# Splitting the last edge chunk of the second layer into four groups across gather, features, messages and sums

A Trainium2 kernel in raw Bass, reviewed for correctness before it was run.

## The reference

~~~python
import numpy as np
import jax
import jax.numpy as jnp
def _softmax(x, axis=-1):
    return jax.nn.softmax(x, axis=axis)
def _gelu(x):
    return jax.nn.gelu(x, approximate=True)
def _silu(x):
    return jax.nn.silu(x)
def _sigmoid(x):
    return jax.nn.sigmoid(x)
def _layernorm(x, axis=-1, eps=1e-05):
    m = jnp.mean(x, axis=axis, keepdims=True)
    v = jnp.var(x, axis=axis, keepdims=True)
    return (x - m) / jnp.sqrt(v + eps)
def _scatter_add(tgt, idx, src, axis=0):
    return tgt.at[idx].add(src)
def _segment_sum(src, seg, n):
    return jax.ops.segment_sum(src, seg, n)
kernel_name = 'mk_gnn_resnorm_d2_gnn_r8_540b69'
def setup_inputs(seed: int=0):
    np.random.seed(seed)
    _w = jnp.asarray
    def _rec_inputs():
        import jax
        import jax.numpy as jnp
        _gk = jax.random.key(seed)
        x = -0.0001079 + 1 * jax.random.normal(jax.random.fold_in(_gk, 1), (12500, 32), jnp.float32)
        _s = jax.random.randint(jax.random.fold_in(_gk, 2), (100000,), 0, 12500, jnp.int32)
        _d = jax.random.randint(jax.random.fold_in(_gk, 3), (100000,), 0, 12500, jnp.int32)
        _loop = jnp.arange(12500, dtype=jnp.int32)
        src = jnp.concatenate([_s, _d, _loop])
        dst = jnp.concatenate([_d, _s, _loop])
        _o = jnp.argsort(dst, stable=True)
        src = src[_o]
        dst = dst[_o]
        edge_attr_32 = 0.000216709 + 1.00012 * jax.random.normal(jax.random.fold_in(_gk, 11), (212500, 32), jnp.float32)
        edge_attr_4 = 0.000714719 + 1.00021 * jax.random.normal(jax.random.fold_in(_gk, 12), (212500, 4), jnp.float32)
        return (x, src, dst, edge_attr_32, edge_attr_4)
    x, src, dst, edge_attr_32, edge_attr_4 = _rec_inputs()
    def _L0_gnn_setup():
        import jax, jax.numpy as jnp
        import numpy as np
        NUM_NODES = 12500
        EMB_DIM = 32
        NUM_EDGES = 200000
        key = jax.random.key(seed)
        k1, k2 = jax.random.split(key)
        edge_index = jax.random.randint(k1, (2, NUM_EDGES), 0, NUM_NODES, dtype=jnp.int64)
        embedding_weight = jax.random.normal(k2, (NUM_NODES, EMB_DIM), dtype=jnp.float32)
        return {'edge_index': edge_index, 'embedding_weight': embedding_weight}
    _L0_gnn_all = _L0_gnn_setup()
    _L0_gnn_in = {k: v for k, v in _L0_gnn_all.items() if k in ()}
    del _L0_gnn_all
    def _L1_gnn_setup():
        import jax, jax.numpy as jnp
        import numpy as np
        MUL = 8
        N_NODES = 12500
        N_EDGES = 100000
        EDGE_DIM = 32
        MLP_DIM = 64
        W_NUMEL = 4 * MUL * MUL
        ALPHA = 0.25
        C110 = 1.0 / np.sqrt(3.0)
        SI_SCALE = 1.0 / np.sqrt(MUL)
        key = jax.random.key(seed)
        ks = jax.random.split(key, 10)
        node_attr = jax.random.normal(ks[0], (N_NODES, 4 * MUL), dtype=jnp.float32)
        edge_index = jax.random.randint(ks[1], (2, N_EDGES), 0, N_NODES, dtype=jnp.int64)
        edge_sh = jax.random.normal(ks[2], (N_EDGES, 4), dtype=jnp.float32)
        edge_feat = jax.random.normal(ks[3], (N_EDGES, EDGE_DIM), dtype=jnp.float32)
        W1 = jax.random.normal(ks[4], (EDGE_DIM, MLP_DIM), dtype=jnp.float32) / np.sqrt(EDGE_DIM)
        b1 = jnp.zeros((MLP_DIM,), dtype=jnp.float32)
        W2 = jax.random.normal(ks[5], (MLP_DIM, W_NUMEL), dtype=jnp.float32) / np.sqrt(MLP_DIM)
        b2 = jnp.zeros((W_NUMEL,), dtype=jnp.float32)
        si_w0 = jax.random.normal(ks[6], (MUL, MUL), dtype=jnp.float32)
        si_w1 = jax.random.normal(ks[7], (MUL, MUL), dtype=jnp.float32)
        return {'node_attr': node_attr, 'edge_index': edge_index, 'edge_sh': edge_sh, 'edge_feat': edge_feat, 'W1': W1, 'b1': b1, 'W2': W2, 'b2': b2, 'si_w0': si_w0, 'si_w1': si_w1}
    _L1_gnn_all = _L1_gnn_setup()
    _L1_gnn_in = {k: v for k, v in _L1_gnn_all.items() if k in ('W1', 'b1', 'W2', 'b2', 'si_w0', 'si_w1')}
    del _L1_gnn_all
    return {'x': x, 'src': src, 'dst': dst, 'edge_attr_32': edge_attr_32, 'edge_attr_4': edge_attr_4, 'L1_gnn_W1': _L1_gnn_in['W1'], 'L1_gnn_b1': _L1_gnn_in['b1'], 'L1_gnn_W2': _L1_gnn_in['W2'], 'L1_gnn_b2': _L1_gnn_in['b2'], 'L1_gnn_si_w0': _L1_gnn_in['si_w0'], 'L1_gnn_si_w1': _L1_gnn_in['si_w1']}
def reference(x, src, dst, edge_attr_32, edge_attr_4, L1_gnn_W1, L1_gnn_b1, L1_gnn_W2, L1_gnn_b2, L1_gnn_si_w0, L1_gnn_si_w1):
    import jax
    import jax.numpy as jnp
    def _L0_gnn_ref(edge_index, embedding_weight):
        import jax, jax.numpy as jnp
        import numpy as np
        NUM_NODES = 12500
        EMB_DIM = 32
        NUM_EDGES = 200000
        row, col = (edge_index[0], edge_index[1])
        n = embedding_weight.shape[0]
        ones = jnp.ones(row.shape[0], dtype=embedding_weight.dtype)
        deg = jax.ops.segment_sum(ones, col, num_segments=n)
        deg_inv_sqrt = jnp.where(deg > 0, jax.lax.rsqrt(jnp.maximum(deg, 1.0)), 0.0)
        norm = deg_inv_sqrt[row] * deg_inv_sqrt[col]
        msgs = embedding_weight[row] * norm[:, None]
        out = jax.ops.segment_sum(msgs, col, num_segments=n)
        return out
    def _L1_gnn_ref(node_attr, edge_index, edge_sh, edge_feat, W1, b1, W2, b2, si_w0, si_w1):
        import jax, jax.numpy as jnp
        import numpy as np
        MUL = 8
        N_NODES = 12500
        N_EDGES = 100000
        EDGE_DIM = 32
        MLP_DIM = 64
        W_NUMEL = 4 * MUL * MUL
        ALPHA = 0.25
        C110 = 1.0 / np.sqrt(3.0)
        SI_SCALE = 1.0 / np.sqrt(MUL)
        n = node_attr.shape[0]
        e = edge_sh.shape[0]
        h = jax.nn.relu(edge_feat @ W1 + b1)
        w = (h @ W2 + b2).reshape(e, 4, MUL, MUL)
        w_000, w_011, w_101, w_110 = (w[:, 0], w[:, 1], w[:, 2], w[:, 3])
        s = node_attr[:, :MUL]
        v = node_attr[:, MUL:].reshape(n, MUL, 3)
        src, dst = (edge_index[0], edge_index[1])
        s_e = s[src]
        v_e = v[src]
        sh0 = edge_sh[:, 0]
        sh1 = edge_sh[:, 1:4]
        m0 = ALPHA * (jnp.einsum('ei,eio->eo', s_e * sh0[:, None], w_000) + C110 * jnp.einsum('eim,em,eio->eo', v_e, sh1, w_110))
        m1 = ALPHA * (jnp.einsum('ei,em,eio->eom', s_e, sh1, w_011) + jnp.einsum('eim,eio->eom', v_e * sh0[:, None, None], w_101))
        out0 = jax.ops.segment_sum(m0, dst, num_segments=n)
        out1 = jax.ops.segment_sum(m1.reshape(e, MUL * 3), dst, num_segments=n).reshape(n, MUL, 3)
        out0 = out0 + SI_SCALE * (s @ si_w0)
        out1 = out1 + SI_SCALE * jnp.einsum('nim,io->nom', v, si_w1)
        return jnp.concatenate([out0, out1.reshape(n, MUL * 3)], axis=-1)
    edge_index = jnp.stack([src, dst])
    x = _layernorm(x + _L0_gnn_ref(edge_index, x), axis=-1)
    x = _layernorm(x + _L1_gnn_ref(x, edge_index, edge_attr_4, edge_attr_32, L1_gnn_W1, L1_gnn_b1, L1_gnn_W2, L1_gnn_b2, L1_gnn_si_w0, L1_gnn_si_w1), axis=-1)
    return x
_drawn_inputs = setup_inputs
def setup_inputs(seed=0):
    import zlib
    import numpy as np
    out = dict(_drawn_inputs(seed))
    spreads = {'L1_gnn_b1': (0.0, 0.1), 'L1_gnn_b2': (0.0, 0.1)}
    factors = {}
    for name, (base, spread) in spreads.items():
        noise = np.random.default_rng([zlib.crc32(name.encode()), seed]).standard_normal(out[name].shape)
        drawn = base * np.exp(spread * noise) if base else spread * noise
        out[name] = jnp.asarray(drawn.astype(out[name].dtype))
    for name, factor in factors.items():
        out[name] = (out[name] * factor).astype(out[name].dtype)
    return out
~~~

## The kernel before

This version passed the check below.

Parts that the change does not touch are left out, as marked.

~~~python
import math
from contextlib import ExitStack
import concourse.bass as bass
from concourse import mybir
F32 = mybir.dt.float32
BF16 = mybir.dt.bfloat16
F16 = mybir.dt.float16
I32 = mybir.dt.int32
ALU = mybir.AluOpType
ACT = mybir.ActivationFunctionType
AX_X = mybir.AxisListType.X
RMAX = bass.bass_isa.ReduceOp.max
P = 128
TPG = 4
GPC = 4
TPC = TPG * GPC
SPC = 2
TPS = TPC // SPC
SW = 76
TWIN = 11
UT = 11
QUARTERS = 4
QUARTER = TPC // QUARTERS
UPP = 8
DVE_TILES = (5,)
CPP = 5
UW = 104
D3 = 96
RANGES = 3
HR = 33
HB = 14
KR = 5
OHS = P + 2
LR = 15
GB = 14
SLACK = 40
WIDE = 512
D = 32
MUL = 8
HID = 64
WN = 4 * MUL * MUL
DM = 8 * MUL
ALPHA = 0.25
C110 = 1.0 / 3.0 ** 0.5
SI_SCALE = 1.0 / MUL ** 0.5
EPS = 1e-5
def gnn_program(nc, x_d, src_d, dst_d, first_d, efT_d, sh_d, w1_d, b1_d, w2_d, si_d, out_d):
    n_out = out_d.shape[0]
    NPAD = x_d.shape[0]
    NP = NPAD // P
    CHUNKS = src_d.shape[0]
    TILES = CHUNKS * TPC
    GROUPS = CHUNKS * GPC
    WIDES = -(-(n_out + SW) // WIDE)
    SUMW = WIDES * WIDE
    NC = P
    SKIPS = -(-NP * D // WIDE)
    PAIRS = CHUNKS // 2
    PT = CPP * TPC + UPP * UT
    PATTERNS = -(-TILES // PT)
    U = PATTERNS * UPP
    DT = U * UT
    CG = (TILES - DT) // TPC
    LAST = TILES - UPP * UT
    REGULAR = (PATTERNS - 1) * PT
    RW = HR * TWIN
    LW = -(-RANGES * RW // 4) * 4
    RISE = n_out / CHUNKS
    NG = NP // GB
    HBS = NP // HB
    SPLITS = 2
    SC = NP // SPLITS
    SHARES = UT - 1
    HPC = GPC // 2
# ... lines 75 to 85 left out
    SRC_LOADS = sum(1 + (unit_tile(n * UPP) % TPC != 0) + ((unit_tile(n * UPP) + UPP * UT) % TPC != 0)
# ... lines 87 to 118 left out
    with ctx:
        def sb(name, shape, dt=F32):
            return ctx.enter_context(nc.sbuf_tensor(name, shape, dt))
        def sem(name):
            return ctx.enter_context(nc.semaphore(name))
        y_d = nc.dram_tensor("scaled_x_table", (NPAD, D), F32).ap()
        x1_d = nc.dram_tensor("x1_table", (NPAD, D), F32).ap()
        x_sb = sb("x_sb", [P, NP, D])
        CW = HR * RANGES * P // 2
# ... lines 128 to 233 left out
        ps = ctx.enter_context(nc.psum_tensor("ps", [P, 8, 512], F32))
# ... lines 235 to 269 left out
        s_degree = sem("s_degree")
        s_root = sem("s_root")
        s_w2x = sem("s_w2x")
        s_table = [sem("s_y_table"), sem("s_x1_table")]
        s_idx = [[sem(f"s_idx{l}_{k}") for k in range(2)] for l in range(2)]
        s_begun = [sem(f"s_begun{l}") for l in range(2)]
        s_scaled = sem("s_scaled")
        s_din = sem("s_din")
        s_src = sem("s_src")
        s_key = sem("s_key")
        s_member = sem("s_member")
        s_tile_at = sem("s_tile_at")
        s_pos = sem("s_pos")
        s_pads = sem("s_pads")
        s_dsb = sem("s_dsb")
        s_place = sem("s_place")
        s_placed = sem("s_placed")
        s_far = sem("s_far")
        s_high_part = sem("s_high_part")
        s_mid_part = sem("s_mid_part")
        s_mlane = sem("s_mlane")
        s_shp = sem("s_shp")
        s_low_part = sem("s_low_part")
        s_rest = sem("s_rest")
        s_ohlow = sem("s_ohlow")
        s_spread = sem("s_spread")
        s_count = sem("s_count")
        s_evict = sem("s_evict")
        s_evict_d = sem("s_evict_d")
        s_apply = sem("s_apply")
        s_dense = sem("s_dense")
        s_dacc = sem("s_dacc")
        s_blank = sem("s_blank")
        s_ohs = sem("s_ohs")
        s_pace = sem("s_pace")
        s_turned = sem("s_turned")
        s_turnedc = sem("s_turnedc")
        s_piece = sem("s_piece")
        s_pick = sem("s_pick")
        s_xrow = sem("s_xrow")
        s_edge = [sem(f"s_edge{k}") for k in range(2)]
        s_g = [[sem(f"s_g{l}_{k}") for k in range(2)] for l in range(2)]
        s_oh = [sem(f"s_oh{l}") for l in range(2)]
# ... lines 313 to 348 left out
        def _(sp):
# ... lines 350 to 356 left out
            sp.dma_start(unit_first[:, 0:U - UPP].rearrange("o (n v) -> o n v", v=UPP),
                         first_row[0][:, :, 0::UT],
                         allow_slow_non_contiguous=True).then_inc(s_din, 16)
            sp.dma_start(unit_first[:, U - UPP:U], first_row[1][:, 0::UT],
                         allow_slow_non_contiguous=True).then_inc(s_din, 16)
            for n in range(PATTERNS):
                to = dsrc[:, n * UPP * UT:(n + 1) * UPP * UT]
# ... lines 364 to 382 left out
            def load_indices(layer, n):
                k = n % 2
                if n >= 2:
                    sp.wait_ge(s_g[layer][k], 16 * TPC * (n // 2))
                elif layer == 1:
                    sp.wait_ge(s_g[0][k], 16 * TPC * ((CG + 1 - k) // 2))
                if layer == 0:
                    for v in range(SPC):
# ... lines 391 to 402 left out
            def load_edges(n):
                k = n % 2
                if n >= 2:
                    sp.wait_ge(s_msg, 2 * (n - 1))
                sp.dma_start(efT[k][:], efT_d[n]).then_inc(s_edge[k], 16)
                sp.dma_start(sh[k][:], sh_d[n]).then_inc(s_edge[k], 16)
# ... lines 409 to 436 left out
        def _(pool):
# ... lines 438 to 467 left out
            for v, (cols, base, pattern) in enumerate(((slice(0, MUL), 3 * MUL, [[-1, MUL]]),
# ... lines 469 to 473 left out
                pool.affine_select(out=places[:, cols], in_=places[:, cols], compare_op=ALU.not_equal, fill=1.0,
                                   base=-DM - base, pattern=pattern, channel_multiplier=1).then_inc(s_places, 1)
            def gather(layer, k, i, rows, table):
                loads = SPC if layer == 0 else 1
                pool.wait_ge(s_idx[layer][k], 16 * loads * i + 16 * loads)
                if not isinstance(i, int) or i:
                    if layer == 0:
                        pool.wait_ge(s_sum[0], 2 * i + k - 1)
                    else:
                        pool.wait_ge(s_ft, 2 * (2 * i + k - 1))
                        pool.wait_ge(s_scal, 2 * (2 * i + k - 1))
                elif layer == 0:
                    pool.wait_ge(s_table[0], 16 * SPLITS)
                else:
                    pool.wait_ge(s_sum[0], CG)
                    pool.wait_ge(s_table[1], 16 * NG)
                pool.sem_inc(s_begun[layer], 1)
                for t in range(TPC):
                    if layer == 0 and t % QUARTER == 0 and (not isinstance(i, int) or i):
                        pool.wait_ge(s_pace, QUARTERS * (2 * i + k - 2) + t // QUARTER + 1)
                        pool.sem_inc(s_begun[0], 1)
                    tile = t if layer == 0 else tile_of(t)
                    pool.indirect_dma_start(
                        rows[k][:, t, :], None, table,
                        bass.IndirectOffsetOnAxis(ap=idx[k][:, tile:tile + 1], axis=0),
                    ).then_inc(s_g[layer][k], 16)
            for layer, rows, source, pairs in ((0, xg, y_d, CG // 2), (1, xg, x1_d, PAIRS)):
                for k in range(2):
                    gather(layer, k, 0, rows, source)
                with pool.Fori(1, pairs) as i:
                    for k in range(2):
                        gather(layer, k, i, rows, source)
                if layer == 0:
                    gather(0, 0, CG // 2, rows, source)
        @block.scalar
        def _(act):
            def clear_sums(layer):
                act.activation(sumT[layer], zero_b[0:sumT[layer].shape[0], 0:1].to_broadcast([sumT[layer].shape[0], SUMW]),
                               ACT.Copy).then_inc(s_zero, 1)
            act.wait_ge(s_bounds, 2)
            for v, places_of in enumerate((rel_tile, rel_b[:])):
                act.wait_ge(s_rel, v + 1)
                above, below = (stage[:, (2 * v + j) * (TILES // 2):(2 * v + j + 1) * (TILES // 2)].bitcast(BF16)
                                for j in range(2))
                act.activation(above, places_of, ACT.Relu, bias=bounds[:, v:v + 1],
                               accum_out=span[:, 2 * v:2 * v + 1]).then_inc(s_offsets, 1)
                act.activation(below, places_of, ACT.Relu, scale=-1.0,
                               accum_out=span[:, 2 * v + 1:2 * v + 2]).then_inc(s_offsets, 1)
            act.wait_ge(s_pool_c, 15)
            act.wait_ge(s_near, 1)
            clear_sums(0)
            act.wait_ge(s_maxdeg, 1)
            act.activation(root[:], root[:], ACT.Sqrt).then_inc(s_root, 1)
            act.wait_ge(s_degree, 1)
            act.wait_ge(s_scaled, SPLITS)
            act.activation(table[:, :, 0:D], blocks, ACT.Copy).then_inc(s_high_part, 1)
            def middle_part():
                act.wait_ge(s_rest, 1)
                act.activation(table[:, :, D:2 * D], blocks, ACT.Copy).then_inc(s_mid_part, 1)
            def evict(u, t):
                i = u * UT + t
# ... lines 535 to 540 left out
                act.activation(counts[u % 2][:, :, t * TWIN:(t + 1) * TWIN].rearrange("p (r h) w -> p r h w", r=RANGES),
                               ps_ring[i % 2].rearrange("p r (h w) -> p r h w", w=TWIN),
                               ACT.Copy).then_inc(s_evict, 1)
            def take_rows(u):
                act.wait_ge(s_apply, u + 1)
                if u >= 1:
                    act.wait_ge(s_placed, u)
                    act.wait_ge(s_dsb, u)
                act.activation(rows_u[:], ps_dense, ACT.Copy).then_inc(s_dsb, 1)
            def deviations(layer, g):
                cut = slice(g * GB, (g + 1) * GB)
                act.wait_ge(s_var[layer], g + 1)
                act.activation(std[:, cut], var[:, cut], ACT.Sqrt, bias=eps[:], scale=1.0 / D).then_inc(s_std[layer], 1)
            def all_deviations(layer):
                act.wait_ge(s_last[layer], 1)
# ... lines 556 to 571 left out
            for q in range(SKIPS):
                parts_of = skip_pieces(q)
                act.wait_ge(s_xt, q + 1)
                act.activation(x1T[q % 2][0:parts_of[-1][1], 0:P * len(parts_of)], ps_xt[0:parts_of[-1][1], 0:P * len(parts_of)],
                               ACT.Copy).then_inc(s_xtc, 1)
                act.wait_ge(s_si, q + 1)
                if q == 0:
                    act.wait_ge(s_table[1], 16 * NG)
                a, b = parts_of[0][0], sum(parts_of[-1])
                act.activation(x_flat[:, a:b], ps_si[:, 0:b - a], ACT.Copy).then_inc(s_sic, 1)
            def rectify(q):
                act.wait_ge(s_h, q + 1)
                if q >= 2:
                    act.wait_ge(s_w, 2 * (q - 1))
                act.activation(hT[q % 2][:], ps_h2, ACT.Relu, bias=b1[:]).then_inc(s_relu, 1)
            def scalars(n):
                k = n % 2
                act.wait_ge(s_g[1][k], 16 * TPC * (n // 2 + 1))
                if n >= 2:
                    act.wait_ge(s_prod, 2 * GPC * (n - 1))
                act.activation(feat[k][:, :, 0::2, :], xg[k][:, :, 0:MUL].unsqueeze(2).to_broadcast([P, TPC, 2, MUL]),
                               ACT.Copy).then_inc(s_scal, 1)
                act.activation(vec[k][:].rearrange("p t m i -> p t i m"),
                               xg[k][:, :, MUL:D].rearrange("p t (i m) -> p t i m", m=3), ACT.Copy).then_inc(s_scal, 1)
            act.wait_ge(s_win, 128)
            act.wait_ge(s_w2x, 11)
            act.wait_ge(s_b2, 9)
            late = {n + 3: g for n, g in rows_at.items()}
            for n in range(CHUNKS):
                rectify(HPC * n)
                scalars(n)
                rectify(HPC * n + 1)
                if n in late:
                    deviations(1, late[n])
            all_deviations(1)
        @block.tensor
        def _(pe):
            ohhi_v = ohhi[:, 0:NP * TPC].rearrange("p (c t) -> p c t", t=TPC)
            ohlo_v = ohlo[:, 0:NC * TPC].rearrange("p (c t) -> p c t", t=TPC)
            ohhi_w = ohhi[:, 2048:2048 + NP * TPC].rearrange("p (c t) -> p c t", t=TPC)
            ohlo_w = ohlo[:, 2048:2048 + NC * TPC].rearrange("p (c t) -> p c t", t=TPC)
            pe.wait_ge(s_pool_c, 15)
            for n in range(CHUNKS):
                if n % 4 == 0:
                    pe.wait_ge(s_toh, n // 4 + 1)
                mm = pe.matmul(ps_count, ones_at[:, CHUNKS - n:2 * CHUNKS - n],
                               oht[:, n // 4 % 4, n % 4].rearrange("p w t -> p (w t)"),
                               start=(n == 0), stop=(n == CHUNKS - 1))
                if n % 4 == 3:
                    mm.then_inc(s_tmm, 1)
            pe.wait_ge(s_near, 1)
            all_near = pe.value_load(near[0:1, 0:1], min_val=0, max_val=1)
            pe.matmul(ps_deg, zero_b[:], zero_b[:, 0:NP], start=True, stop=False)
            with pe.If(all_near == 1):
# ... lines 626 to 631 left out
            with pe.Else():
                with pe.Fori(0, PAIRS) as i:
                    for k, (a, b) in enumerate(((ohhi_v, ohlo_v), (ohhi_w, ohlo_w))):
# ... lines 635 to 637 left out
                        mm.then_inc(s_dmm, 1)
            pe.matmul(ps_deg, zero_b[:], zero_b[:, 0:NP], start=False, stop=True).then_inc(s_degree, 1)
            pe.wait_ge(s_maxdeg, 1)
            pe.wait_ge(s_tile_at, 2)
            pe.transpose(ps_pos, node_at, ident[0:U, 0:U]).then_inc(s_tile_at, 1)
            chunks_in, units_in, groups_out = [0], [0], [0]
            def wait_sums_bank():
                if chunks_in[0]:
                    pe.wait_ge(s_acc[0], SPC * chunks_in[0])
                if units_in[0]:
                    pe.wait_ge(s_dacc, units_in[0])
                if groups_out[0]:
                    pe.wait_ge(s_ld[0], groups_out[0])
            def window_sums(n):
                k = n % 2
                pe.wait_ge(s_g[0][k], 16 * TPC * (n // 2 + 1))
                pe.wait_ge(s_oh[0], n + 1)
                wait_sums_bank()
                chunks_in[0] += 1
                for t in range(TPC):
                    mm = pe.matmul(ps_sum[0][:, t // TPS, :], xg[k][:, t, :], oh[0][k][:, t, :],
                                   start=(t % TPS == 0), stop=(t % TPS == TPS - 1))
                mm.then_inc(s_sum[0], 1)
            def message_sums(n, tiles=range(TPS)):
                k = n % 2
                if tiles[0] == 0:
                    pe.wait_ge(s_msg, 2 * n + 2)
                    pe.wait_ge(s_oh[1], n + 1)
                    if n >= 1:
                        pe.wait_ge(s_acc[1], SPC * n)
                for t in tiles:
                    mm = pe.matmul(ps_pair, msg[k][:, SPC * t:SPC * (t + 1), :].rearrange("p s f -> p (s f)"), oh[1][k][:, t::TPS, :],
                                   start=(t == 0), stop=(t == TPS - 1))
                if tiles[-1] == TPS - 1:
                    mm.then_inc(s_sum[1], 1)
            def wide_sums(layer, rows, n, landed):
                HALVES = TPC // 2
                with pe.Fori(0, WIDES) as v:
                    if layer == 0:
                        pe.wait_ge(*landed)
                    else:
                        pe.wait_ge(s_msg, 2 * n + 2)
                    for m in range(HALVES):
                        pe.wait_ge(s_woh[layer], n * (WIDES * HALVES) + v * HALVES + m + 1)
                        for t in range(2):
                            row = 2 * m + t if layer == 0 else slot_of(2 * m + t)
                            mm = pe.matmul(ps_wide[layer], rows[:, row, :], wide_oh[layer][:, t, :],
                                           start=(m == 0 and t == 0), stop=(m == HALVES - 1 and t == 1))
# ... lines 686 to 729 left out
            def place_unit(u):
# ... lines 731 to 733 left out
                units_in[0] += 1
                pe.matmul(ps_unit, rows_u[:], place_u[:], start=True, stop=True).then_inc(s_placed, 1)
            def turn(u):
                for t in range(UT):
# ... lines 738 to 748 left out
            def pick_rows(tile):
                pe.wait_ge(s_ohs, tile * 2 + 3)
                pe.matmul(ps_low, ohlow[:, 0, 0:P], ident_b[:], start=True, stop=True).then_inc(s_turned, 1)
                pe.wait_ge(s_turnedc, tile + 1)
                for j in range(HBS):
# ... lines 754 to 807 left out
            def hidden_pair(n, k, m, edges, first):
# ... lines 809 to 812 left out
                pe.matmul(ps_h2, w1[:, 2 * m:2 * m + 2, :].rearrange("p g h -> p (g h)"), efT[k][:],
                          start=True, stop=True).then_inc(s_h, 1)
            def weights(n, j, first=False):
                if not first:
                    pe.wait_ge(s_prod, 2 * (GPC * n + j - 1))
                for v in range(2):
                    pe.matmul(ps_bank[j % 2][v], ones_b[:],
# ... lines 820 to 828 left out
            def chunk(n, k, edges, at, sums, pieces=1):
                hidden_pair(n, k, 0, edges, at == 0)
                weights(n, 0, at == 0)
                weights(n, 1, at == 0)
                hidden_pair(n, k, 1, edges, False)
                if at and pieces == 2:
                    sums(n - 1, range(0, TPS // 2))
                weights(n, 2)
                weights(n, 3)
                if at and pieces == 2:
                    sums(n - 1, range(TPS // 2, TPS))
                elif at:
                    sums(n - 1)
            with pe.If(all_near == 1):
                for n in range(CHUNKS):
                    chunk(n, n % 2, 32 * (n // 2) + 32, n,
                          message_sums, 2)
                    if n in rows_at:
                        sums_to_rows(1, rows_at[n], n - 1, 0, range(0, GB // 2))
                    if n - 1 in rows_at:
                        sums_to_rows(1, rows_at[n - 1], n - 2, 0, range(GB // 2, GB))
                message_sums(CHUNKS - 1)
                sums_to_rows(1, NG - 1, CHUNKS, 0)
            with pe.Else():
                for k in range(2):
                    chunk(k, k, 32, k, lambda m: wide_sums(1, message_rows(m), m, None))
                with pe.Fori(1, PAIRS) as i:
                    for k in range(2):
                        chunk(2 * i + k, k, 32 * i + 32, 2, lambda m: wide_sums(1, msg[1 - k], m, None))
                wide_sums(1, message_rows(CHUNKS - 1), CHUNKS - 1, None)
                for g in range(NG):
                    sums_to_rows(1, g, CHUNKS, 0)
        @block.vector
        def _(dve):
            steps = [0]
            def step(ins):
                steps[0] += 1
                ins.then_inc(s_dve_c, 1)
                dve.wait_ge(s_dve_c, steps[0])
            dve.wait_ge(s_in, 64)
            dve.tensor_tensor(rel_tile, dst_i[:], first_tile_i, ALU.subtract).then_inc(s_rel, 1)
            first_of = first_i[:].rearrange("p (m q) -> p m q", q=GPC // SPC)[:, :, 0:1]
            dve.tensor_tensor(rel_b[:].rearrange("p (m t) -> p m t", t=TPS), dst_i[:].rearrange("p (m t) -> p m t", t=TPS),
                              first_of.to_broadcast([P, CHUNKS * SPC, TPS]), ALU.subtract).then_inc(s_rel, 1)
            dve.wait_ge(s_pool_c, 1)
            step(dve.tensor_copy(lane_f[:], lane_i[:]))
            step(dve.tensor_copy(lane[:], lane_f[:, 0:NC].unsqueeze(2).to_broadcast([P, NC, TPC])))
            dve.wait_ge(s_rel, 2)
            def tile_one_hots(i):
                if i >= 4:
                    dve.wait_ge(s_tmm, i - 3)
# ... lines 880 to 886 left out
            dve.tensor_copy(near_lanes[:, 0:WIDE], lane_f[:]).then_inc(s_dve_c, 1)
            dve.tensor_scalar(near_lanes[:, WIDE:2 * WIDE], lane_f[:], float(WIDE), None, ALU.add).then_inc(s_dve_c, 1)
            dve.tensor_scalar(near_lanes[:, 2 * WIDE:LW], lane_f[:, 0:LW - 2 * WIDE], 2.0 * WIDE, None,
                              ALU.add).then_inc(s_dve_c, 1)
            dve.tensor_copy(low_lanes[:, :, 0:43], lane_f[:, 0:P + 1].rearrange("p (a b) -> p a b", b=43)).then_inc(s_dve_c, 1)
            steps[0] += 4
# ... lines 893 to 913 left out
            dve.tensor_tensor(node_at[:, 0:UT * TWIN].rearrange("u (t w) -> u t w", w=TWIN),
                              tile_at.unsqueeze(2).to_broadcast([U, UT, TWIN]),
                              lane_f[0:U, 0:TWIN].unsqueeze(1).to_broadcast([U, UT, TWIN]), ALU.add).then_inc(s_tile_at, 1)
            dve.wait_ge(s_span, 1)
            step(dve.tensor_reduce(near_f[:, 0:1], spans[:], AX_X, ALU.max))
# ... lines 919 to 932 left out
            with dve.If(all_near == 1):
                dve.tensor_tensor(node_f.rearrange("p (w t) -> p w t", w=TWIN),
                                  tile_i.unsqueeze(1).to_broadcast([CHUNKS, TWIN, TPC]),
                                  lane_f[0:CHUNKS, 0:TWIN].unsqueeze(2).to_broadcast([CHUNKS, TWIN, TPC]),
                                  ALU.add).then_inc(s_ndoh, 1)
                dve.wait_ge(s_ndoh, 1)
                dve.tensor_copy(node_i, node_f).then_inc(s_ndoh, 1)
# ... lines 940 to 950 left out
                for i in range(TWIN):
# ... lines 952 to 960 left out
                    dve.tensor_tensor(ahi[:, 0:NP, :], ahi[:, 0:NP, :],
                                      count2[:, cut].unsqueeze(1).to_broadcast([CHUNKS, NP, TPC]),
                                      ALU.mult).then_inc(s_ndoh, 1)
            with dve.Else():
                dve.wait_ge(s_toh, CHUNKS // 4)
# ... lines 966 to 987 left out
            for q in range(SPLITS):
                c = slice(q * SC, (q + 1) * SC)
                dve.tensor_tensor(blocks[:, c, :], x_sb[:, c, :],
                                  dinv[:, c].unsqueeze(2).to_broadcast([P, SC, D]), ALU.mult).then_inc(s_scaled, 1)
            dve.memset(var[:], 1.0).then_inc(s_key, 1)
            dve.wait_ge(s_src, 16 * SRC_LOADS)
# ... lines 994 to 1000 left out
            for to, of, offset in zip(counted_places(key), counted_places(high), counted_tiles(rel_tile)):
                dve.scalar_tensor_tensor(out=to, in0=of, scalar=float(TWIN), in1=offset, op0=ALU.mult,
                                         op1=ALU.add).then_inc(s_key, 1)
            dve.wait_ge(s_tile_at, 3)
            dve.tensor_copy(pos[:], ps_pos).then_inc(s_pos, 1)
# ... lines 1006 to 1008 left out
            dve.memset(w2t[:], 0.0).then_inc(s_w2x, 1)
            dve.tensor_scalar(w2, w2, ALPHA, None, ALU.mult).then_inc(s_w2x, 1)
            dve.wait_ge(s_w2x, 3)
            dve.tensor_scalar(w2[:, :, 128:192], w2[:, :, 128:192], C110, None, ALU.mult).then_inc(s_w2x, 1)
            dve.scalar_tensor_tensor(out=si[:], in0=si[:], scalar=SI_SCALE, in1=ident[:], op0=ALU.mult,
                                     op1=ALU.add).then_inc(s_w2x, 1)
            dve.wait_ge(s_w2x, 5)
            w2v = w2.rearrange("p v (c i o) -> p v c i o", c=4, i=MUL)
# ... lines 1017 to 1024 left out
            for v in range(3):
                dve.wait_ge(s_b2, 3 * v + 2)
                part = slice(32 * v, 32 * v + 1)
                dve.tensor_copy(b2p[part], b2f[part].unsqueeze(1).to_broadcast([1, 2, WN])).then_inc(s_b2, 1)
                if v < 2:
                    dve.tensor_copy(b2h, b2f).then_inc(s_b2, 1)
                    dve.wait_ge(s_b2, 3 * v + 4)
                    dve.tensor_tensor(b2f, b2f, b2h, ALU.subtract).then_inc(s_b2, 1)
            def tiles(t, first, count):
                if isinstance(first, int):
                    return t[:, first:first + count]
                return t[:, bass.ds(first, count)]
            def one_hots(layer, n):
                k = n % 2
                if n >= 2:
# ... lines 1040 to 1060 left out
            def add_wide_sums(layer, n, reduced=None, of=None):
                HALVES = TPC // 2
# ... lines 1063 to 1195 left out
            def add_picked_rows(m, t):
# ... lines 1197 to 1205 left out
                for j in range(HBS):
# ... lines 1207 to 1209 left out
                    dve.tensor_tensor(picked, ps_piece[j].rearrange("p (h f) -> p h f", f=D),
                                      ohhigh[:, j * HB:(j + 1) * HB].unsqueeze(2).to_broadcast([P, HB, D]),
                                      ALU.mult).then_inc(s_pick, 1)
                    dve.wait_ge(s_pick, tile * (2 * HBS) + 2 * j + 1)
                    dve.tensor_reduce(part_rows[:, j, :], picked.rearrange("p h f -> p f h"), AX_X,
                                      ALU.add).then_inc(s_pick, 1)
                dve.wait_ge(s_pick, tile * (2 * HBS) + 2 * HBS)
                dve.tensor_reduce(xg[0][:, bass.ds(t, 1), :].rearrange("p t f -> p (t f)"),
                                  part_rows.rearrange("p j f -> p f j"), AX_X, ALU.add).then_inc(s_xrow, 1)
            for layer in range(2):
                dve.sem_inc(s_wmm[layer], 1)
            dve.wait_ge(s_key, 7)
            dve.wait_ge(s_pos, 1)
            with dve.If(all_near == 1):
                for u in range(U + 2):
                    for t in range(UT):
# ... lines 1226 to 1254 left out
                        if t == 9 and u in groups_at:
                            g = groups_at[u]
                            fetch_rows(0, g, z_row[:])
                            centre(0, g, z_row[:]).then_inc(s_last[0] if g == NG - 1 else s_var[0], 1)
                scale(0, NG - 1, z_row[:], NG)
            with dve.Else():
# ... lines 1261 to 1287 left out
            dve.wait_ge(s_mlane, 1)
            def harmonics(n, k, edges):
                dve.wait_ge(s_edge[k], edges)
                dve.tensor_copy(ps_sh[k].rearrange("p (t q) m -> p t q m", q=SPC),
                                sh[k][:].rearrange("p (q t) m -> p t q m", q=SPC)).then_inc(s_shp, 1)
            def features(n, k, landed, first):
                dve.wait_ge(s_g[1][k], landed)
                dve.wait_ge(s_shp, n + 1)
                if not first:
                    dve.wait_ge(s_prod, 2 * GPC * n)
                    dve.wait_ge(s_ft, 2 * n)
                dve.tensor_tensor(dots[:], xg[k][:, :, MUL:D].rearrange("p t (i m) -> p t i m", m=3),
                                  ps_sh[k][:, :, 1:4].unsqueeze(2).to_broadcast([P, TPC, MUL, 3]),
                                  ALU.mult).then_inc(s_ft, 1)
                dve.wait_ge(s_ft, 2 * n + 1)
                dve.tensor_reduce(feat[k][:, :, 1, :], dots[:], AX_X, ALU.add).then_inc(s_ft, 1)
            def products(n, k, j, first):
                g = GPC * n + j
                b = j % 2
                dve.wait_ge(s_w, g + 1)
                if not first:
                    dve.wait_ge(s_red, g - 1)
                cut = slice(TPG * j, TPG * (j + 1))
                dve.tensor_tensor(
# ... lines 1312 to 1314 left out
                    .to_broadcast([P, TPG, 3, MUL, MUL]),
                    ALU.mult).then_inc(s_prod, 1)
                dve.tensor_tensor(
                    prod[b][:, :, 3:6],
                    ps_w[b][:, :, 3 * MUL * MUL:].rearrange("p t (o i) -> p t o i", o=MUL).unsqueeze(2)
                    .to_broadcast([P, TPG, 3, MUL, MUL]),
                    vec[k][:, cut].unsqueeze(3).to_broadcast([P, TPG, 3, MUL, MUL]),
                    ALU.mult).then_inc(s_prod, 1)
            def reduce_products(n, k, j):
                g = GPC * n + j
                dve.wait_ge(s_prod, 2 * g + 2)
                dve.tensor_reduce(
                    msg[k][:, TPG * j:TPG * (j + 1), 2 * MUL:DM],
                    prod[j % 2].rearrange("p t c o i -> p t (c o) i"),
                    AX_X, ALU.add).then_inc(s_red, 1)
            def messages(n, k):
                dve.wait_ge(s_red, GPC * n + GPC)
                dve.tensor_tensor(msg[k][:, :, 4 * MUL:DM], msg[k][:, :, 4 * MUL:DM],
                                  ps_sh[k][:, :, 0:1].to_broadcast([P, TPC, 4 * MUL]), ALU.mult).then_inc(s_msg, 1)
                dve.tensor_tensor(msg[k][:, :, 0:3 * MUL].rearrange("p t (m o) -> p t m o", m=3),
                                  msg[k][:, :, 2 * MUL:3 * MUL].unsqueeze(2).to_broadcast([P, TPC, 3, MUL]),
                                  ps_sh[k][:, :, 1:4].unsqueeze(3).to_broadcast([P, TPC, 3, MUL]),
                                  ALU.mult).then_inc(s_msg, 1)
            def edge_chunk(n, k, edges, landed, at, near_sums, centred=None, ready=None):
                first = at == 0
                harmonics(n, k, edges)
                features(n, k, landed, first)
                dve.wait_ge(s_ft, 2 * n + 2)
                dve.wait_ge(s_scal, 2 * n + 2)
                if at >= 2:
                    dve.wait_ge(s_sum[1], n - 1)
                if near_sums and at >= 1:
                    bases = load_bases(TPC * (n - 1))
# ... lines 1348 to 1354 left out
                        add_wide_sums(1, n - 1, GPC * n + 1)
                    if centred is not None:
                        z = blocks_of(z_sb, centred)
                        if j == 1:
                            fetch_rows(1, centred, z)
                        if j == 2:
                            mean_of(1, centred, z)
                        if j == 3:
                            less_mean(1, centred, z)
                    if ready is not None and j == 1:
                        inverse(1, ready, ready + 1)
                    if ready is not None and j == 2:
                        scaled(1, ready, blocks_of(z_sb, ready))
                    if near_sums and j == 3 and at >= 1:
                        add_sums(n - 1, bases)
                reduce_products(n, k, GPC - 1)
                if centred is not None:
                    squares(1, z)
                messages(n, k)
                if centred is not None:
                    variance(1, centred).then_inc(s_var[1], 1)
            with dve.If(all_near == 1):
                for n in range(CHUNKS):
                    edge_chunk(n, n % 2, 32 * (n // 2) + 32, 16 * TPC * (n // 2 + 1), n, True, rows_at.get(n - 2), rows_at.get(n - 4))
                add_sums(CHUNKS - 1, load_bases(TPC * (CHUNKS - 1)))
                fetch_rows(1, NG - 1, blocks_of(z_sb, NG - 1))
                centre(1, NG - 1, blocks_of(z_sb, NG - 1)).then_inc(s_last[1], 1)
                scale(1, NG - 1, blocks_of(z_sb, NG - 1), NG)
            with dve.Else():
                dve.sem_inc(s_var[1], NG - 1)
                for k in range(2):
                    edge_chunk(k, k, 32, 16 * TPC, k, False)
                with dve.Fori(1, PAIRS) as i:
                    for k in range(2):
                        edge_chunk(2 * i + k, k, 32 * i + 32, 16 * TPC * i + 16 * TPC, 2, False)
                add_wide_sums(1, CHUNKS - 1, GPC * CHUNKS)
                normalise(1, z_sb)
def kernel(**inputs):
    import numpy as np
    import concourse.bacc as bacc
    from concourse.bass_utils import run_bass_kernel_spmd
    x, src, dst = (np.asarray(inputs[n]) for n in ("x", "src", "dst"))
    ef, sh = np.asarray(inputs["edge_attr_32"]), np.asarray(inputs["edge_attr_4"])
    w1, b1 = np.asarray(inputs["L1_gnn_W1"]), np.asarray(inputs["L1_gnn_b1"])
    w2, b2 = np.asarray(inputs["L1_gnn_W2"]), np.asarray(inputs["L1_gnn_b2"])
    si0, si1 = np.asarray(inputs["L1_gnn_si_w0"]), np.asarray(inputs["L1_gnn_si_w1"])
    n, e = x.shape[0], src.shape[0]
    chunks = -(-e // (P * TPC))
    chunks += chunks % 2
    ep = chunks * P * TPC
    rows = -(-(n + 1) // P) * P
    def padded(a, count, value=0):
        out = np.full((count, *a.shape[1:]), value, a.dtype)
        out[:a.shape[0]] = a
        return out
    dst_p = padded(dst, ep, n)
    w1_g = np.zeros((P, GPC, HID), w1.dtype)
# ... lines 1412 to 1436 left out
    args = [nc.dram_tensor(f"in_{name}", a.shape, mybir.dt.from_np(a.dtype), kind="ExternalInput").ap()
            for name, a in arrays.items()]
    out = nc.dram_tensor("out_rows", (n, D), F32, kind="ExternalOutput").ap()
# ... lines 1440 to 1443 left out
~~~

## The change

The last chunk of the message-passing layer leaves a serial tail: its features wait for all sixteen gathers, and its sums wait for all its messages. The change gives the final gather one semaphore per group of four tiles (`s_tail`). ScalarE, VectorE and TensorE can then process that chunk group by group, each group starting when its own rows land. `last_chunk` replaces the final `edge_chunk` on both the near path and the fallback path, and it folds the previous chunk's sums in after the first group's products.

~~~diff
--- before.py
+++ after.py
@@ -287,8 +287,9 @@
         s_far = sem("s_far")
         s_high_part = sem("s_high_part")
         s_mid_part = sem("s_mid_part")
         s_mlane = sem("s_mlane")
+        s_tail = [sem(f"s_tail{j}") for j in range(GPC)]
         s_shp = sem("s_shp")
         s_low_part = sem("s_low_part")
         s_rest = sem("s_rest")
         s_ohlow = sem("s_ohlow")
@@ -495,17 +496,20 @@
                     tile = t if layer == 0 else tile_of(t)
                     pool.indirect_dma_start(
                         rows[k][:, t, :], None, table,
                         bass.IndirectOffsetOnAxis(ap=idx[k][:, tile:tile + 1], axis=0),
-                    ).then_inc(s_g[layer][k], 16)
+                    ).then_inc(s_tail[t // TPG] if layer == 1 and k and isinstance(i, int) and i else s_g[layer][k], 16)
             for layer, rows, source, pairs in ((0, xg, y_d, CG // 2), (1, xg, x1_d, PAIRS)):
                 for k in range(2):
                     gather(layer, k, 0, rows, source)
-                with pool.Fori(1, pairs) as i:
+                with pool.Fori(1, pairs - layer) as i:
                     for k in range(2):
                         gather(layer, k, i, rows, source)
                 if layer == 0:
                     gather(0, 0, CG // 2, rows, source)
+                else:
+                    for k in range(2):
+                        gather(1, k, PAIRS - 1, rows, source)
         @block.scalar
         def _(act):
             def clear_sums(layer):
                 act.activation(sumT[layer], zero_b[0:sumT[layer].shape[0], 0:1].to_broadcast([sumT[layer].shape[0], SUMW]),
@@ -592,16 +596,31 @@
                 act.activation(feat[k][:, :, 0::2, :], xg[k][:, :, 0:MUL].unsqueeze(2).to_broadcast([P, TPC, 2, MUL]),
                                ACT.Copy).then_inc(s_scal, 1)
                 act.activation(vec[k][:].rearrange("p t m i -> p t i m"),
                                xg[k][:, :, MUL:D].rearrange("p t (i m) -> p t i m", m=3), ACT.Copy).then_inc(s_scal, 1)
+            def scalars_by_groups(n):
+                k = n % 2
+                act.wait_ge(s_prod, 2 * GPC * (n - 1))
+                for j in range(GPC):
+                    cut = slice(TPG * j, TPG * (j + 1))
+                    act.wait_ge(s_tail[j], 16 * TPG)
+                    act.activation(feat[k][:, cut, 0::2, :],
+                                   xg[k][:, cut, 0:MUL].unsqueeze(2).to_broadcast([P, TPG, 2, MUL]),
+                                   ACT.Copy).then_inc(s_scal, 1)
+                    act.activation(vec[k][:, cut].rearrange("p t m i -> p t i m"),
+                                   xg[k][:, cut, MUL:D].rearrange("p t (i m) -> p t i m", m=3),
+                                   ACT.Copy).then_inc(s_scal, 1)
             act.wait_ge(s_win, 128)
             act.wait_ge(s_w2x, 11)
             act.wait_ge(s_b2, 9)
             late = {n + 3: g for n, g in rows_at.items()}
             for n in range(CHUNKS):
                 rectify(HPC * n)
-                scalars(n)
+                if n < CHUNKS - 1:
+                    scalars(n)
                 rectify(HPC * n + 1)
+                if n == CHUNKS - 1:
+                    scalars_by_groups(n)
                 if n in late:
                     deviations(1, late[n])
             all_deviations(1)
         @block.tensor
@@ -659,10 +678,13 @@
                                    start=(t % TPS == 0), stop=(t % TPS == TPS - 1))
                 mm.then_inc(s_sum[0], 1)
             def message_sums(n, tiles=range(TPS)):
                 k = n % 2
+                if n == CHUNKS - 1:
+                    pe.wait_ge(s_msg, 2 * n + tiles[-1] + 1)
                 if tiles[0] == 0:
-                    pe.wait_ge(s_msg, 2 * n + 2)
+                    if n < CHUNKS - 1:
+                        pe.wait_ge(s_msg, 2 * n + 2)
                     pe.wait_ge(s_oh[1], n + 1)
                     if n >= 1:
                         pe.wait_ge(s_acc[1], SPC * n)
                 for t in tiles:
@@ -846,16 +868,18 @@
                     if n in rows_at:
                         sums_to_rows(1, rows_at[n], n - 1, 0, range(0, GB // 2))
                     if n - 1 in rows_at:
                         sums_to_rows(1, rows_at[n - 1], n - 2, 0, range(GB // 2, GB))
-                message_sums(CHUNKS - 1)
+                for j in range(GPC):
+                    message_sums(CHUNKS - 1, range(2 * j, 2 * j + 2))
                 sums_to_rows(1, NG - 1, CHUNKS, 0)
             with pe.Else():
                 for k in range(2):
                     chunk(k, k, 32, k, lambda m: wide_sums(1, message_rows(m), m, None))
                 with pe.Fori(1, PAIRS) as i:
                     for k in range(2):
                         chunk(2 * i + k, k, 32 * i + 32, 2, lambda m: wide_sums(1, msg[1 - k], m, None))
+                pe.wait_ge(s_msg, 2 * CHUNKS + 2 * GPC - 2)
                 wide_sums(1, message_rows(CHUNKS - 1), CHUNKS - 1, None)
                 for g in range(NG):
                     sums_to_rows(1, g, CHUNKS, 0)
         @block.vector
@@ -1372,22 +1396,63 @@
                     squares(1, z)
                 messages(n, k)
                 if centred is not None:
                     variance(1, centred).then_inc(s_var[1], 1)
+            def last_chunk(near_sums):
+                n, k = CHUNKS - 1, 1
+                harmonics(n, k, 32 * PAIRS)
+                dve.wait_ge(s_shp, n + 1)
+                dve.wait_ge(s_prod, 2 * GPC * n)
+                dve.wait_ge(s_sum[1], n - 1)
+                if near_sums:
+                    one_hots(1, n)
+                    bases = load_bases(TPC * (n - 1))
+                def group_features(j):
+                    cut = slice(TPG * j, TPG * (j + 1))
+                    dve.wait_ge(s_tail[j], 16 * TPG)
+                    dve.tensor_tensor(dots[:, cut], xg[k][:, cut, MUL:D].rearrange("p t (i m) -> p t i m", m=3),
+                                      ps_sh[k][:, cut, 1:4].unsqueeze(2).to_broadcast([P, TPG, MUL, 3]),
+                                      ALU.mult).then_inc(s_ft, 1)
+                    dve.wait_ge(s_ft, 2 * n + 2 * j + 1)
+                    dve.tensor_reduce(feat[k][:, cut, 1, :], dots[:, cut], AX_X, ALU.add).then_inc(s_ft, 1)
+                def group_messages(j):
+                    cut = slice(TPG * j, TPG * (j + 1))
+                    dve.wait_ge(s_red, GPC * n + j + 1)
+                    dve.tensor_tensor(msg[k][:, cut, 4 * MUL:DM], msg[k][:, cut, 4 * MUL:DM],
+                                      ps_sh[k][:, cut, 0:1].to_broadcast([P, TPG, 4 * MUL]), ALU.mult).then_inc(s_msg, 1)
+                    dve.tensor_tensor(msg[k][:, cut, 0:3 * MUL].rearrange("p t (m o) -> p t m o", m=3),
+                                      msg[k][:, cut, 2 * MUL:3 * MUL].unsqueeze(2).to_broadcast([P, TPG, 3, MUL]),
+                                      ps_sh[k][:, cut, 1:4].unsqueeze(3).to_broadcast([P, TPG, 3, MUL]),
+                                      ALU.mult).then_inc(s_msg, 1)
+                for j in range(GPC):
+                    group_features(j)
+                    dve.wait_ge(s_ft, 2 * n + 2 * j + 2)
+                    dve.wait_ge(s_scal, 2 * n + 2 * j + 2)
+                    products(n, k, j, False)
+                    reduce_products(n, k, j)
+                    if j == 0:
+                        if near_sums:
+                            add_sums(n - 1, bases)
+                        else:
+                            add_wide_sums(1, n - 1, GPC * n + 1)
+                    group_messages(j)
             with dve.If(all_near == 1):
-                for n in range(CHUNKS):
+                for n in range(CHUNKS - 1):
                     edge_chunk(n, n % 2, 32 * (n // 2) + 32, 16 * TPC * (n // 2 + 1), n, True, rows_at.get(n - 2), rows_at.get(n - 4))
+                last_chunk(True)
                 add_sums(CHUNKS - 1, load_bases(TPC * (CHUNKS - 1)))
                 fetch_rows(1, NG - 1, blocks_of(z_sb, NG - 1))
                 centre(1, NG - 1, blocks_of(z_sb, NG - 1)).then_inc(s_last[1], 1)
                 scale(1, NG - 1, blocks_of(z_sb, NG - 1), NG)
             with dve.Else():
                 dve.sem_inc(s_var[1], NG - 1)
                 for k in range(2):
                     edge_chunk(k, k, 32, 16 * TPC, k, False)
-                with dve.Fori(1, PAIRS) as i:
+                with dve.Fori(1, PAIRS - 1) as i:
                     for k in range(2):
                         edge_chunk(2 * i + k, k, 32 * i + 32, 16 * TPC * i + 16 * TPC, 2, False)
+                edge_chunk(CHUNKS - 2, 0, 32 * PAIRS, 16 * TPC * PAIRS, 2, False)
+                last_chunk(False)
                 add_wide_sums(1, CHUNKS - 1, GPC * CHUNKS)
                 normalise(1, z_sb)
 def kernel(**inputs):
     import numpy as np
~~~

## The check

The check is the build for the chip, then a run in the instruction-level simulator with its race detector on. The run must end, and the outputs must be finite and agree with the reference within bounds. The ways it can end:

A. it passes
B. a data race: two accesses to the same memory (SBUF, PSUM or DRAM) that nothing orders, a PSUM bank conflict among them
C. a semaphore race: a wait that different increments can meet, or an increment or clear that is not ordered with a wait and can change what the wait sees
D. deadlock or hang: instructions wait on each other for ever, whether the build finds the cycle, the simulator stops, or the run times out
E. NaN or inf turns up in an output or on the way
F. wrong values: finite, but they differ from the reference by more than the check allows
G. a read of memory that was never written or still holds another tile's data, or an access out of bounds
H. the build refuses the kernel: no space, an operand or instruction that the hardware rules do not allow, or a check of the builder such as low-precision accumulation
I. the chip stops the program with an error

## The review, before the run

Sizes: 212500 edges give CHUNKS = 104 and PAIRS = 52. The last chunk is n = 103, k = 1, with groups g = 412 to 415.

**Gathers, safe.** The layer-1 loop now covers i = 1..50, and the unrolled call uses i = 51.
- Only k = 1 with a nonzero int `i` selects `s_tail[t // TPG]`, so each tail semaphore gets 4 × 16 = 64. Its waits ask for `16 * TPG` = 64.
- `s_g[1][1]` now ends at 51 × 256. Its visible users for n = 103 were replaced, and `load_indices(1, 103)` needs only 256 × 51.
- Reuse of `xg[1]` waits for `s_ft` and `s_scal` at 204, which means chunk 101 is done.

**ScalarE, safe.** `rectify(207)` now precedes `scalars_by_groups`.
- It needs the second `hidden_pair`, which sits behind `weights(103, 1)`. That waits for `s_prod` 824, all from chunk 102, so this move makes no cycle.
- `feat[1]` and `vec[1]` are protected by `s_prod` ≥ 816.

**VectorE buffers, safe.**
- `dots` was last read by chunk 102's reduce. DVE already waited for `s_ft` ≥ 206 in that chunk.
- `msg[1]` is protected by `s_sum[1]` ≥ 102.
- `prod[b]` is protected by `s_red` ≥ g − 1 inside `products`.
- `group_messages(j)` waits for `s_red` ≥ 4n + j + 1.

**Message counts, safe.**
- Piece j on PE waits for `2 * n + tiles[-1] + 1` = 206 + 2j + 2. That matches two increments per group, and tiles 2j and 2j+1 read slots 4j to 4j+3.
- The total is 214, and the fallback waits for 208 + 8 − 2 = 214.

**Dropped normalisation work.** `last_chunk` does no `centred` or `ready` work. At about 120 nodes per chunk, group 5 ends near chunk 90, so `rows_at` should not reach keys 99 or 101.

**Least trusted: the place of `add_sums(n - 1, bases)` in `last_chunk`.** It runs at `j == 0`. The old code ran it at `j == 3`, after all four products.

PE order in `chunk(103, ...)` is unchanged: `weights(n, 2)`, `weights(n, 3)`, then `sums(n - 1, range(TPS // 2, TPS))`. Only that second half, with `tiles[-1] == TPS - 1`, raises `s_sum[1]` to 103. The body of `add_sums` is not shown, but it reads chunk 102's finished PSUM sums, so it must wait for that value.

Counting `s_prod` at two increments per group:
- After chunk 102 it is 824. After `products(103, 1, 0, False)` it is 826.
- `weights(103, 2)` waits for 2 × (412 + 1) = 826 and passes.
- `weights(103, 3)` waits for 2 × (412 + 2) = 828, which needs `products` of j = 1.
- DVE issues j = 1 only after `add_sums(102)` returns, and `add_sums(102)` waits for the second half of `message_sums(102)`.
- That half stands behind `weights(103, 3)` in PE's queue. The Trainium skill's "TensorE: Matmul & The Clock Gate" says matmuls keep program order, so nothing can overtake.

PE waits for DVE and DVE waits for PE. No other engine increments `s_prod`. ACT and Pool cannot break the cycle, because `s_scal` and the tail gathers are not what is missing.

The fallback path has the same cycle. With `pieces=1`, `sums(n - 1)` also follows `weights(n, 3)`, and `add_wide_sums(1, n - 1, GPC * n + 1)` runs at j = 0. It therefore does not matter which branch `all_near` selects.

The stall comes before any final output is compared, and no unordered access was found ahead of it. The four extra semaphores are unlikely to exhaust the 256 on the core, of which some are reserved.

Chances: A 4%, B 3%, C 2%, D 87%, E 0.5%, F 1.5%, G 0.5%, H 1%, I 0.5%.

Forecast: D

## The result

The version deadlocked.

~~~text
DeadlockException: Deadlock detected!
simulate(): machine quiescent with 33 timeline(s) still parked — deadlock:
  core 0 I-24056: parked on DeviceAcquire { device: Engine { engine: PE, component: WAIT_STAGE }, role: OTHER, parts: DeviceParts { mask: 65535, mode: 0 } }
  core 0 I-24056: parked on SemWait { wait: SyncWait { sync_type: semaphore, id: 210, ant_name: Some("s_prod"), wait_mode: sem_ge_imm, wait_value: Some(828), wait_reg: None }, receive_overhead_ns: 29 }
  core 0 I-24057: parked on DeviceAcquire { device: Engine { engine: PE, component: WAIT_STAGE }, role: OTHER, parts: DeviceParts { mask: 65535, mode: 0 } }
  core 0 I-24059: parked on DeviceAcquire { device: Engine { engine: PE, component: WAIT_STAGE }, role: OTHER, parts: DeviceParts { mask: 65535, mode: 0 } }
  core 0 I-24060: parked on DeviceAcquire { device: Engine { engine: PE, component: WAIT_STAGE }, role: OTHER, parts: DeviceParts { mask: 65535, mode: 0 } }
  core 0 I-24061: parked on DeviceAcquire { device: Engine { engine: PE, component: WAIT_STAGE }, role: OTHER, parts: DeviceParts { mask: 65535, mode: 0 } }
  core 0 I-24062: parked on DeviceAcquire { device: Engine { engine: PE, component: WAIT_STAGE }, role: OTHER, parts: DeviceParts { mask: 65535, mode: 0 } }
  core 0 I-24063: parked on DeviceAcquire { device: Engine { engine: PE, component: WAIT_STAGE }, role: OTHER, parts: DeviceParts { mask: 65535, mode: 0 } }
  core 0 I-24064: parked on DeviceAcquire { device: Engine { engine: PE, component: WAIT_STAGE }, role: OTHER, parts: DeviceParts { mask: 65535, mode: 0 } }
  core 0 I-38397: parked on SemWait { wait: SyncWait { sync_type: semaphore, id: 175, ant_name: Some("s_sum1"), wait_mode: sem_ge_imm, wait_value: Some(103), wait_reg: None }, receive_overhead_ns: 11 }
  core 0 I-39474: parked on SemWait { wait: SyncWait { sync_type: semaphore, id: 96, ant_name: Some("barrier_Pool_Activation_PE_DVE_SP_gather"), wait_mode: sem_ge_imm, wait_value: Some(4), wait_reg: None }, receive_overhead_ns: 8 }
  core 0 I-4699: parked on SemWait { wait: SyncWait { sync_type: semaphore, id: 192, ant_name: Some("s_last1"), wait_mode: sem_ge_imm, wait_value: Some(1), wait_reg: None }, receive_overhead_ns: 4 }
  core 0 I-783: parked on SemWait { wait: SyncWait { sync_type: semaphore, id: 198, ant_name: Some("s_row1"), wait_mode: sem_ge_imm, wait_value: Some(7), wait_reg: None }, receive_overhead_ns: 0 }
  Core 0: DVE waits for PE, PE waits for DVE.
  The program has branches, so an instruction said to be still to come may never run.
[cut]
~~~

## The repair

A later version passed the same check. Against the failing version:

~~~diff
--- before.py
+++ after.py
@@ -1423,23 +1423,22 @@
                                       msg[k][:, cut, 2 * MUL:3 * MUL].unsqueeze(2).to_broadcast([P, TPG, 3, MUL]),
                                       ps_sh[k][:, cut, 1:4].unsqueeze(3).to_broadcast([P, TPG, 3, MUL]),
                                       ALU.mult).then_inc(s_msg, 1)
                 for j in range(GPC):
                     group_features(j)
                     dve.wait_ge(s_ft, 2 * n + 2 * j + 2)
                     dve.wait_ge(s_scal, 2 * n + 2 * j + 2)
                     products(n, k, j, False)
                     reduce_products(n, k, j)
-                    if j == 0:
-                        if near_sums:
-                            add_sums(n - 1, bases)
-                        else:
-                            add_wide_sums(1, n - 1, GPC * n + 1)
+                    if near_sums and j == 3:
+                        add_sums(n - 1, bases)
+                    if not near_sums and j == 1:
+                        add_wide_sums(1, n - 1, GPC * n + 1)
                     group_messages(j)
             with dve.If(all_near == 1):
                 for n in range(CHUNKS - 1):
                     edge_chunk(n, n % 2, 32 * (n // 2) + 32, 16 * TPC * (n // 2 + 1), n, True, rows_at.get(n - 2), rows_at.get(n - 4))
                 last_chunk(True)
                 add_sums(CHUNKS - 1, load_bases(TPC * (CHUNKS - 1)))
                 fetch_rows(1, NG - 1, blocks_of(z_sb, NG - 1))
                 centre(1, NG - 1, blocks_of(z_sb, NG - 1)).then_inc(s_last[1], 1)
                 scale(1, NG - 1, blocks_of(z_sb, NG - 1), NG)
~~~

## Why

The fault is the place of this call in `last_chunk`, which applies to both branches:

`if j == 0:` … `add_sums(n - 1, bases)` or `add_wide_sums(1, n - 1, GPC * n + 1)`.

There are 104 chunks, so the last is n = 103. Each `products` call adds two to `s_prod`. After chunk 102 the count is 2 × 4 × 103 = 824.

**Code order on VectorE, near path, chunk 103:**
1. `products(n, k, 0, False)` brings `s_prod` to 826.
2. `reduce_products(n, k, 0)` and then `add_sums(102)` follow. Its body is not printed, but the tool shows a wait for `s_sum1` at 103. The only such wait printed in `last_chunk` asks for n − 1 = 102, so 103 most likely belongs to the hidden body of `add_sums` for chunk 102.
3. `products` for j = 1, which would bring `s_prod` to 828, comes only after that.

**Code order on TensorE, in `chunk(103, ...)`:**
1. The first half of `message_sums(102)` runs. It does not increment `s_sum[1]`, because its `tiles[-1]` is not `TPS - 1`.
2. `weights(n, 2)` waits for `2 * (GPC * n + j - 1)` = 2 × 413 = 826 and passes.
3. `weights(n, 3)` waits for 2 × 414 = 828.
4. `sums(n - 1, range(TPS // 2, TPS))` comes after it. Only this call raises `s_sum[1]` to 103.

TensorE's increment of `s_sum[1]` stands behind its wait for 828. VectorE's increment to 828 stands behind its wait for 103. Neither can move.

The tool reports both of these waits: `s_prod` with `wait_value: Some(828)` and `s_sum1` with `wait_value: Some(103)`. It adds "DVE waits for PE, PE waits for DVE." The other PE entries are queued behind the first. `s_last1` is incremented on this path only after `last_chunk`, so that wait is a consequence. The `s_row1` and barrier waits look like consequences too, though their code is not printed.

The branch can be inferred. The PE wait has an immediate value and `wait_reg: None`. On the near path chunk 103 is unrolled in Python. On the fallback path it lies inside `pe.Fori(1, PAIRS)`, with a wait that depends on `i`. This points to the near path, though the message does not name the branch.

**The repair.** It moves the two calls and changes no wait or count.
- `if near_sums and j == 3:` puts `add_sums(102)` after `products` for j = 3. By then VectorE has brought `s_prod` past 828 without waiting for those sums, so `weights(n, 3)` and the second half of the sums can run. This restores the `j == 3` condition that `edge_chunk` uses. It cures the cycle rather than silencing the check.
- `if not near_sums and j == 1:` does the same for the fallback. After `products` for j = 1 the count is 828, so `wide_sums` for chunk 102 is no longer blocked by that wait.

The repair has no other lines. The rest of the change stayed as it was, and the version passed: the tail semaphores, grouped activations, split `message_sums` and shortened loops.

By the same count, j == 1 would also break the cycle on the near path (not run). A place after `products` for j = 1 is the least that the arithmetic asks for.

The evidence does not settle whether the fallback path would really have hung. The count says it would if `add_wide_sums` waits for TensorE's `wide_sums`, but its body is not printed and no run shows that path stuck. It also shows no timing. After the repair, chunk 103's first `message_sums` piece still waits for `s_acc[1]` at `SPC * n`, which appears to be supplied by `add_sums(102)`. How much overlap the grouping gains is therefore open.

## On a chip

The fault would do harm on a chip too: both engines would wait for ever and the execute would end in a timeout, since the cycle lies in the program's own semaphore waits and not in a rule of the checker. This rests on the code and on the Trainium skill's "Debugging Trainium Hangs", which names unsatisfiable semaphore waits as a cause of hangs; no chip run is shown.

## The review in hindsight

The review was right, in letter and in cause. The deciding step was to count `s_prod` at the point where VectorE reaches the moved call: "After `products(103, 1, 0, False)` it is 826", against "`weights(103, 3)` waits for 2 × (412 + 2) = 828". It then placed the second half of `message_sums(102)` behind that wait in TensorE's queue. The tool printed the same 828, and 103 for `s_sum1`.

It inferred the wait inside the unprinted `add_sums` from what that function must read, and said so; the printed wait for `s_sum1` at 103 agrees with it.

One statement was firmer than its support: "The fallback path has the same cycle." The count makes this likely, but the body of `add_wide_sums` is not printed, and the immediate wait value in the message points to the near path alone. The review did not settle which branch would run, so its forecast leaned on this statement; the outcome, which appears to come from the near path, did not.

## What to carry to other kernels

When a consumer call moves earlier in one engine's stream, write down each semaphore's count at the new place, and check that the producer engine can reach the awaited increment with nothing further from the engine whose call moved. Look at the waits that stand before the increment in the producer's queue, not only at the increment. In a software pipeline where one engine hands weights over and the other hands products back, work for the previous chunk whose awaited increment is queued behind the producer's waits on the current chunk may be slotted in only after enough of the current chunk's increments have been issued to let the producer pass those waits.
